# A change to a kernel

A Trainium2 kernel in raw Bass. Each change is traced through the code before it is run; then its result is given, and at the end why.

## The inputs

From the reference program:

~~~python
kernel_name = 'mk_flamingo_gated_d4_seqx_r8_2cd954'
~~~

The reference program's inputs, by name, type and shape:

~~~text
x: float32 [32, 64, 256]
ctx_2048: float32 [32, 64, 256]
mask_BxS2_bk0: bool [32, 64]
g_xattn: float32 [4]
g_ffn: float32 [4]
L0_ffn_gate_w: float32 [8, 256]
L0_ffn_w1: float32 [8, 256, 176]
L0_ffn_w3: float32 [8, 256, 176]
L0_ffn_w2: float32 [8, 176, 256]
L0_ffn_sw1: float32 [256, 352]
L0_ffn_sw3: float32 [256, 352]
L0_ffn_sw2: float32 [352, 256]
L1_xattn_Wq: float32 [256, 256]
L1_xattn_Wg: float32 [256, 256]
L1_xattn_bg: float32 [256]
L1_xattn_Wkv: float32 [512, 256]
L1_xattn_Wo: float32 [256, 256]
L1_ffn_router_w: float32 [8, 256]
L1_ffn_gate_w: float32 [8, 512, 256]
L1_ffn_up_w: float32 [8, 512, 256]
L1_ffn_down_w: float32 [8, 256, 512]
L2_xattn_Wq: float32 [256, 256]
L2_xattn_Wk: float32 [64, 256]
L2_xattn_Wv: float32 [64, 256]
L2_xattn_Wfc: float32 [256, 256]
L2_xattn_bfc: float32 [256]
L2_ffn_W1: float32 [7, 256, 256]
L2_ffn_Wg: float32 [7, 256, 256]
L2_ffn_W2: float32 [7, 256, 256]
L2_ffn_Ws1: float32 [256, 256]
L2_ffn_Wsg: float32 [256, 256]
L2_ffn_Ws2: float32 [256, 256]
L2_ffn_gate_w: float32 [256, 7]
L2_ffn_gate_b: float32 [7]
L2_ffn_biases: float32 [7]
L3_xattn_decay: float32 []
L3_xattn_W_in: float32 [256, 256]
L3_xattn_b_in: float32 [256]
L3_xattn_W_out: float32 [256, 256]
L3_xattn_b_out: float32 [256]
L3_xattn_gamma: float32 [256]
L3_xattn_beta: float32 [256]
L3_ffn_w1: float32 [1024, 256]
L3_ffn_w2: float32 [256, 1024]
~~~

## The kernel

This version passes the check below. Parts that the changes do not touch are left out, as marked.

~~~python
from contextlib import ExitStack
import numpy as np
import concourse.bass as bass
from concourse import mybir
ACT = mybir.ActivationFunctionType
ALU = mybir.AluOpType
AX = mybir.AxisListType
F32 = mybir.dt.float32
F32R = mybir.dt.float32r
BF16 = mybir.dt.bfloat16
F16 = mybir.dt.float16
I32 = mybir.dt.int32
# ... lines 13 to 15 left out
P = 128
D = 256
DC = D // P
BATCH, SEQ = 32, 64
TOK = BATCH * SEQ
TILES = TOK // P
BT = 4
BLK = BT * P
BLOCKS = TILES // BT
LN_EPS = 1e-5
QUANT_EPS = 1e-5
MAGIC = 1.5 * 2.0 ** 23
# ... lines 28 to 40 left out
def build_program(nc, io):
    ctx = ExitStack()
    with ctx:
# ... lines 44 to 49 left out
        X = sb("resid", [P, TILES, D])
        ident = sb("ident", [P, P])
# ... lines 52 to 57 left out
        xn = sb("xn", [P, BT, D])
# ... lines 59 to 61 left out
        ln_rstd = sb("ln_rstd", [P, TILES])
        xhi_at = nc.sbuf_base
# ... lines 64 to 68 left out
        ctx_sb = sb("ctx_sb", [P, BT, D])
# ... lines 70 to 80 left out
        bank = [ctx.enter_context(nc.psum_tensor(f"bank{i}", [P, 512], F32)) for i in range(8)]
        def over(name, base, at, shape, dt=F32):
            return nc.alloc_sbuf_tensor_at(name, shape, dt, offset=base + 4 * at)
# ... lines 84 to 109 left out
        class Phase:
            def __init__(self, prefix, count):
                self.all = [sem(f"{prefix}_{i}") for i in range(count)]
# ... lines 113 to 118 left out
        early, late = Phase("early", 28), Phase("late", 32)
# ... lines 120 to 131 left out
        weight.loaded, weight.turned, weight.ready = sems("weight", "loaded turned ready")
# ... lines 133 to 151 left out
        def setup_gpsimd(pool):
            pool.memset(ident[:, :], 0.0).then_inc(const_set, 1)
            pool.memset(ones[:, :], 1.0).then_inc(const_set, 1)
            pool.memset(neg_half[:, :], -0.5).then_inc(const_set, 1)
            pool.memset(magic[:, :], MAGIC).then_inc(const_set, 1)
# ... lines 157 to 160 left out
            pool.tensor_copy(identb[:, :], ident[:, :]).then_inc(ident_set, 1)
# ... lines 162 to 168 left out
        norm_sems = sems("norm", "stat rstd xn tp hi lo")
        def next_stat(dve, t):
            dve.bn_stats(flat(ln_stat[:, ds(t, 1), :]), x_tile(t)).then_inc(norm_sems[0], 1)
        def make_norm(sublayer, parts=None, split=None, turn=0):
            n = Names()
            n.stat, n.rstd, n.xn, n.tp, n.hi, n.lo = norm_sems
# ... lines 175 to 184 left out
            def gpsimd_rstd(pool, i):
# ... lines 186 to 188 left out
                pool.tensor_tensor(ln_rstd[:, tiles], ln_ve[:, tiles], neg_half[:, tiles], ALU.pow).then_inc(n.rstd, BT - 1)
# ... lines 190 to 193 left out
            def gpsimd_pair(pool, c):
# ... lines 195 to 197 left out
                pool.tensor_tensor(ln_rstd[:, tiles], ln_ve[:, tiles], neg_half[:, tiles], ALU.pow).then_inc(n.rstd, 1)
            def vector_tile(dve, t, k, into):
# ... lines 200 to 204 left out
                dve.tensor_scalar(into, x_tile(t), flat(ln_mv[:, ds(t, 1), 0:1]), ln_rstd[:, ds(t, 1)],
                                  ALU.subtract, ALU.mult).then_inc(n.xn, 1)
# ... lines 207 to 215 left out
            def tensor(pe, i, tiles=xn, at=0):
                for c in range(DC):
                    for k in range(BT):
                        if c == 0:
                            pe.wait_ge(n.xn, (n.first + i) * BT + k + 1)
# ... lines 221 to 245 left out
            def gpsimd(pool):
                pool.memset(of_row, 0.0).then_inc(scan.masks, 1)
                for h in range(2):
                    pool.wait_ge(scan.masks, 1 + h)
                    pool.affine_select(out=of_row, in_=of_row, compare_op=ALU.not_equal, fill=1.0,
                                       base=1 - SEQ * (h + 1), pattern=[[1, SEQ]], channel_multiplier=1).then_inc(scan.masks, 1)
# ... lines 252 to 283 left out
        RING = 4
# ... lines 285 to 292 left out
        def layer0_attention(before, done):
# ... lines 294 to 299 left out
            low_max, bias, total, inv, scale = lay(RING), lay(2), lay(RING), lay(2), lay(2)
# ... lines 301 to 317 left out
            def gpsimd(pool):
                flat_same = allowed.rearrange("h t (b j) -> h t b j", b=2)
                pool.memset(allowed, 1.0).then_inc(s.same, 1)
                pool.memset(half_of, 1.0).then_inc(s.same, 1)
                pool.wait_ge(s.same, 2)
                pool.affine_select(out=flat_same, in_=flat_same, compare_op=ALU.is_equal, fill=0.0, base=0,
                                   pattern=[[0, TILES], [-1, 2], [0, SEQ]], channel_multiplier=1).then_inc(s.same, 1)
                by_half = half_of.rearrange("h (b j) -> h b j", b=2)
                pool.affine_select(out=by_half, in_=by_half, compare_op=ALU.is_equal, fill=0.0, base=0,
                                   pattern=[[-1, 2], [0, SEQ]], channel_multiplier=1).then_inc(s.same, 1)
                for i in range(BLOCKS):
                    pool.wait_ge(norm.stat, (i + 1) * 2 * BT)
                    norm.gpsimd_rstd(pool, i)
# ... lines 331 to 335 left out
            def scalar(act):
                scalar_in(act, 0, 0)
                def step(t, k):
                    j = k % 2
                    if inside(t - 2):
# ... lines 341 to 343 left out
                        act.activation(probT[:, j, :], TURN[j][:, 0:P], ACT.Copy, scale=gates[:, 0:1]).then_inc(s.probT, 1)
# ... lines 345 to 359 left out
            def vector(dve):
# ... lines 361 to 378 left out
                def step(t, k):
# ... lines 380 to 391 left out
                    if inside(t):
                        dve.wait_ge(s.soft, t * SOFT + 1)
                        dve.tensor_scalar(bias[:, j:j + 1], low_max[:, k:k + 1], D ** -0.5, None, ALU.mult).then_inc(s.soft, 1)
                    if inside(t - 2):
                        dve.wait_ge(s.sums, t * 2 - 3)
                        dve.scalar_tensor_tensor(scale[:, j:j + 1], low_max[:, k2:k2 + 1], BARRED / 16, inv[:, j:j + 1], ALU.is_lt, ALU.mult).then_inc(s.sums, 1)
                        dve.wait_ge(s.out, t - 1)
                        dve.wait_ge(s.sums, t * 2 - 2)
                        dve.scalar_tensor_tensor(x_tile(t - 2), OUT[j][:, 0:D], scale[:, j:j + 1], x_tile(t - 2), ALU.mult, ALU.add).then_inc(done, 1)
# ... lines 401 to 414 left out
            def tensor(pe):
                tensor_in(pe, 0, 0)
                def step(t, k):
# ... lines 418 to 430 left out
                    if inside(t - 1):
                        hold(pe, s.exp, t)
                        pe.transpose(TURN[1 - j][:, 0:P], prob[:, 1 - j, :], ident[:, :]).then_inc(s.probT_ps, 1)
# ... lines 434 to 469 left out
            def gpsimd(pool):
                pool.memset(earlier, 1.0).then_inc(r.zeroed, 1)
                pool.wait_ge(r.zeroed, use * 2 + 1)
                pool.affine_select(out=earlier, in_=earlier, compare_op=ALU.is_gt, fill=0.0, base=0,
                                   pattern=[[1, E], [-1, E]], channel_multiplier=0).then_inc(r.zeroed, 1)
# ... lines 475 to 520 left out
        whole_sems = sems("whole", "raw size total chain ternary tern shifted w_tp w up relu once prod peak pair rate turned "
                            "wholeT down acc")
        tern_raw = sems("tern_raw", "0 1 2")
        def make_ternary():
            w = Names()
            E, I = 8, 512
# ... lines 527 to 572 left out
            def vector(dve, i, op):
                m, h, x = w.OPS[op]
                n = expert(i)
                to, src = half(w.tern[:, n], i, m, h), half(raw_m[slot_of[i]], i, m, h)
                if x == 0:
                    dve.tensor_scalar(to, src, below[:, m, n:n + 1], None, ALU.is_lt).then_inc(below_there, 1)
                else:
                    dve.wait_ge(below_there, 6 * i + 2 * m + h + 1)
                    dve.scalar_tensor_tensor(to, src, above[:, m, n:n + 1], to, ALU.is_gt, ALU.subtract).then_inc(tern, 1)
# ... lines 582 to 633 left out
        IN_RING, OUT_RING, AHEAD_IN = 7, 4, 4
# ... lines 635 to 651 left out
        def make_sorter(E, K, NT, EACH, use, gate, router, small, lay, p, rows, columns, biased, everywhere=False, in_slots=False):
# ... lines 653 to 660 left out
            tiles_of, first, end, by_rank = lay(E), lay(E), lay(E), lay(E)
# ... lines 662 to 871 left out
        def sorted_experts(name, sublayer, split, turn, gate, before, done, g, experts, top, inner, shared_inner, router_args, at,
                           load_shared, load_routed, steps_at, beside):
            E, K, I, SI, NT = experts, top, inner, shared_inner, g.NT
# ... lines 875 to 930 left out
            value, index = small(K, TILES), small(K, TILES, dt=U32)
            tiles_of, first, end = small(E), small(E), small(E)
# ... lines 933 to 948 left out
            through = (xn, ctx_sb)
# ... lines 950 to 955 left out
            def scalar_norm(act, i):
                act.wait_ge(p.shift, i + 1)
                if i >= 2:
                    act.wait_ge(p.kept[i % 2], 16 * (i // 2))
                for k in range(BT):
                    t = i * BT + k
                    act.activation(through[i % 2][:, k, :], X[:, t, :], ACT.Identity, scale=ln_rstd[:, t:t + 1],
                                   bias=shift[:, t:t + 1]).then_inc(norm.xn, 1)
            def vector_shift(dve, i):
                tiles = slice(i * BT, (i + 1) * BT)
                dve.wait_ge(norm.rstd, sublayer * TILES + (i + 1) * BT)
                dve.scalar_tensor_tensor(shift[:, tiles], ln_mv[:, tiles, 0], -1.0, ln_rstd[:, tiles], ALU.mult, ALU.mult).then_inc(p.shift, 1)
# ... lines 968 to 995 left out
            def sync(sp):
                def keep(i):
                    sp.wait_ge(norm.xn, (norm.first + i) * BT + BT)
                    sp.dma_start(g.tokens.rearrange("(i k p) d -> i p k d", k=BT, p=P)[i], through[i % 2][:, :, :]).then_inc(p.kept[i % 2], 16)
# ... lines 1000 to 1038 left out
            def gpsimd(pool):
# ... lines 1040 to 1082 left out
                for j in range(NT):
                    pool.wait_ge(s.lo, j + 1)
                    if j == 0:
                        pool.sem_clear(late.range)
# ... lines 1087 to 1089 left out
            def scalar(act):
# ... lines 1091 to 1117 left out
                for j in range(NT + 2):
# ... lines 1119 to 1131 left out
                    if j >= 2:
# ... lines 1133 to 1136 left out
                        act.activation(y_out[:, i % OUT_RING, :], bank[6 + i % 2][:, 0:D], ACT.Copy,
                                       scale=got[:, i % IN_RING, D + 1:D + 2]).then_inc(s.out, 1)
# ... lines 1139 to 1180 left out
            def vector_places(dve):
# ... lines 1182 to 1193 left out
                dve.tensor_copy(index, value).then_inc(p.where, 1)
# ... lines 1195 to 1325 left out
            def tensor(pe):
# ... lines 1327 to 1355 left out
                for j in range(NT + 2):
# ... lines 1357 to 1369 left out
                    if 1 <= j <= NT:
# ... lines 1371 to 1374 left out
                        for c in range(DC):
                            if c == 0:
                                beside.tensor(pe, j, bank[4 + i % 2])
                            tp = pe.transpose(bank[4 + i % 2][0:KR, c * P:(c + 1) * P], act32[:, i % 2, c * KR:(c + 1) * KR], ident[:, :])
# ... lines 1379 to 1394 left out
        def layer0_experts(before, done):
# ... lines 1396 to 1435 left out
            beside.scale = ternary.beside_scale
# ... lines 1437 to 1439 left out
        def layer1_attention(before, done):
# ... lines 1441 to 1456 left out
            bias_rows = ctx_sb[0:3, 0, :]
# ... lines 1458 to 1462 left out
            (
                s.mask, s.ones, s.in_ps, s.inT, s.keyq_ps, s.val_ps, s.neg, s.grown, s.keyq, s.values,
                s.gate, s.sum_ps, s.sum, s.num, s.den, s.att, s.attT_ps, s.attT, s.out, s.part, s.parts
            ) = late.of("mask ones in_ps inT keyq_ps val_ps neg grown keyq values gate sum_ps sum num den att "
                     "attT_ps attT out part parts")
            was = count_weights(loaded=16 * 5, turned=4, ready=DC * 4)
# ... lines 1469 to 1482 left out
            def sync(sp):
                for t in range(RING - 1, TILES):
                    if t >= RING:
                        load_context(sp, (t,))
                    if t == RING - 1:
                        sp.wait_ge(weight.turned, was.turned + 4)
# ... lines 1489 to 1493 left out
            def gpsimd(pool):
                v = head_mask[:, 0:P].rearrange("p (h j) -> p h j", h=HC)
                pool.memset(head_mask[:, :], 1.0).then_inc(s.mask, 1)
                pool.wait_ge(s.mask, 1)
                for half, (base, sign) in enumerate(((0, 1), (HD - 1, -1))):
                    if half:
                        pool.wait_ge(s.mask, 3)
                    pool.affine_select(out=v, in_=v, compare_op=ALU.is_ge, fill=0.0, base=base,
                                       pattern=[[-sign * HD, HC], [0, HD]], channel_multiplier=sign).then_inc(s.mask, 1)
                    pool.affine_select(out=head_mask[:, P:AUG], in_=head_mask[:, P:AUG], compare_op=ALU.is_ge, fill=0.0, base=base,
                                       pattern=[[-sign * HD, HC]], channel_multiplier=sign).then_inc(s.mask, 1)
                pool.wait_ge(*before)
                for c in range(PAIRS):
                    layer0_tail.combined(pool, 2 * c + 2)
                    if c == PAIRS - 1:
                        pool.sem_clear(early.range)
                    norm.gpsimd_pair(pool, c)
# ... lines 1511 to 1513 left out
            def scalar(act):
                for j, (_, w, _, n) in enumerate(weights):
                    act.wait_ge(weight.turned, was.turned + j + 1)
# ... lines 1517 to 1520 left out
                def step(t, k):
# ... lines 1522 to 1531 left out
                    if inside(t):
                        act.wait_ge(s.keyq_ps, t + 1)
                        act.activation(neg[:, j, :], KEYQ[:, :], ACT.Relu, scale=-1.0).then_inc(s.neg, 1)
                        act.wait_ge(s.neg, t + 1)
                        act.activation(grown[:, j, :], neg[:, j, :], ACT.Exp, scale=-1.0).then_inc(s.grown, 1)
                        act.wait_ge(s.val_ps, t + 1)
                        act.activation(values[:, j, :, 0:P], VAL[:, 0:D].rearrange("p (c e) -> p c e", c=DC), ACT.Copy).then_inc(s.values, 1)
                        act.activation(gate[:, j, :], VAL[:, D:2 * D], ACT.Tanh, scale=0.5).then_inc(s.gate, 1)
                every_tile(act, step)
            def vector_norm(dve, t, k):
                norm.vector_tile(dve, t, k, xn[:, k, :])
            def vector_bias(dve):
# ... lines 1544 to 1552 left out
                link(dve.tensor_scalar(bias_parts, bias_part[:, 0, :], ident[0:3, 0:1], None, ALU.mult))
                link(dve.scalar_tensor_tensor(bias_parts, bias_part[:, 1, :], ident[0:3, 1:2], bias_parts, ALU.mult, ALU.add))
                dve.scalar_tensor_tensor(bias_parts, bias_part[:, 2, :], ident[0:3, 2:3], bias_parts, ALU.mult, ALU.add).then_inc(s.parts, 1)
            def vector(dve):
# ... lines 1557 to 1565 left out
                def step(t, k):
# ... lines 1567 to 1576 left out
                    if inside(t - 1):
                        dve.wait_ge(s.sum_ps, t)
                        for b in range(2):
                            dve.tensor_tensor(summary[:, 1 - j, b], SUM[b][:, 0:DC * AUG].rearrange("p (c a) -> p c a", c=DC),
                                              head_mask[:, :].unsqueeze(1).to_broadcast([P, DC, AUG]), ALU.mult).then_inc(s.sum, 1)
# ... lines 1582 to 1608 left out
            def tensor_in(pe, t, k):
                hold(pe, ctx_here[k], t // RING * 16 + 16 if isinstance(t, int) else (t - k) * (16 // RING) + 16)
                hold(pe, norm.xn, norm.first * BT + t + 1)
                for c in range(DC):
                    pe.transpose(IN[:, c * P:(c + 1) * P], xn[:, k, c * P:(c + 1) * P], ident[:, :])
                for c in range(DC):
                    tp = pe.transpose(IN[:, D + c * P:D + (c + 1) * P], ctx_in[:, k, c * P:(c + 1) * P], ident[:, :])
                tp.then_inc(s.in_ps, 1)
            def tensor(pe):
                pe.wait_ge(weight.loaded, was.loaded + 16 * 5)
                for j, (_, _, a0, n) in enumerate(weights):
                    for c in range(DC):
                        for a in range(n):
                            at = (c * n + a) * P
                            tp = pe.transpose(bank[j + at // 512][:, at % 512:at % 512 + P], raw_w[:, a0 + a, c * P:(c + 1) * P], ident[:, :])
                    tp.then_inc(weight.turned, 1)
# ... lines 1625 to 1630 left out
                def step(t, k):
# ... lines 1632 to 1662 left out
                    if inside(t - 1):
                        hold(pe, s.sum, t * 2)
# ... lines 1665 to 1676 left out
                        if t == 0:
                            pe.wait_ge(s.parts, 2)
                        pe.matmul(VAL[:, D:2 * D], ones_b, bias_parts, start=False, stop=True).then_inc(s.val_ps, 1)
                    if inside(t - 1):
                        hold(pe, s.att, t)
                        if not isinstance(t, int) or t >= 2:
                            hold(pe, done, before[1] + t - 1)
                        for c in range(DC):
                            tp = pe.transpose(OUT[:, c * P:(c + 1) * P], attended[:, 1 - j, c * P:(c + 1) * P], ident[:, :])
                        tp.then_inc(s.attT_ps, 1)
# ... lines 1687 to 1693 stand in the diff
            n.first = use * BLOCKS
            peak, rate = lay(BT), lay(TILES)
            n.step = lay(TILES)
            shifted = scratch.rearrange("p (j k d) -> p j k d", j=2, k=BT)
            def vector(dve, norm, i, tiles):
                g = n.first + i
                block = slice(i * BT, (i + 1) * BT)
                dve.wait_ge(norm.xn, (norm.first + i) * BT + BT)
                dve.tensor_reduce(peak, tiles[:, :, :], AX.X, ALU.max, apply_absolute_value=True).then_inc(n.chain, 1)
                dve.wait_ge(n.chain, g * 2 + 1)
                dve.tensor_scalar(n.step[:, block], peak, QUANT_EPS, 1.0 / 127, ALU.max, ALU.mult).then_inc(n.chain, 1)
                dve.wait_ge(n.chain, g * 2 + 2)
                dve.reciprocal(rate[:, block], n.step[:, block]).then_inc(n.scale, 1)
                dve.wait_ge(n.scale, g + 1)
                if use == 0 and i in POOL_BLOCKS:
                    return
                if i >= 2:
                    dve.wait_ge(n.tp, g - 1)
                for k in range(BT):
                    dve.tensor_scalar(shifted[:, i % 2, k, :], tiles[:, k, :], rate[:, i * BT + k:i * BT + k + 1], MAGIC,
                                      ALU.mult, ALU.add).then_inc(n.shifted, 1)
# ... lines 1715 to 1736 stand in the diff
        layer2_early, layer1_tail = Names(), Names()
        layer2_weights, layer2_entry = Names(), Names()
        def layer1_experts(before, done):
            E, K, I = 8, 2, 512
            IC = I // P
            NT = K * TILES + E - 1
            MAT, EACH = ternary.MAT, 3 * ternary.MAT
            ROW = D // 2 + 1
            GATE, UP, DOWN = 0, 1, 2
            FIRST_ROWS, LEAD = 8, 14
# ... lines 1747 to 1755 left out
            (
                s.raw, s.size, s.total, s.chain, s.gate, s.tern, s.shifted, s.w_tp, s.w, s.up, s.relu, s.once,
                s.prod, s.peak, s.pair, s.rate, s.turned, s.wholeT, s.down, s.acc1
# ... lines 1759 to 1777 left out
            xT = over("f1_xT", xhi_at, 0, [P, 2, DC, BLK])
            rounded = over("f1_rounded", xhi_at, 2048, [P, 2, BT, D])
            row_out = over("f1_row_out", xhi_at, 4096, [P, 2, BT, ROW])
            columns = [over(f"f1_columns{k}", xhi_at, 5136 + k * TILES * NT, [P, TILES, 2, NT], F16)[:, :, :, :] for k in range(K)]
            xq = over("f1_xq", xhi_at, 0, [P, 2, DC, P], BF16)
            relu = over("f1_relu", xhi_at, 256, [P, 2, I])
            once = over("f1_once", xhi_at, 1280, [P, 2, I])
            prod = over("f1_prod", xhi_at, 2304, [P, 4, I])
            shifted = over("f1_shifted", xhi_at, 4352, [P, 2, I])
            wholeT = over("f1_wholeT", xhi_at, 5376, [P, 2, I], BF16)
            y_out = over("f1_y", xhi_at, 5888, [P, OUT_RING, D])
# ... lines 1789 to 1793 left out
            through = (xn, ctx_sb)
# ... lines 1795 to 1802 left out
            after.up = after.relu = after.peak = after.wholeT = after.down = after.shifted = after.turned = NT
# ... lines 1804 to 1816 left out
            def gpsimd(pool):
                pool.wait_ge(*before)
                pool.sem_clear(late.range)
                router.gpsimd(pool)
                norm.gpsimd_stats(pool)
                pool.wait_ge(p.slots, 1)
                for i in range(2):
                    pool.wait_ge(p.kept[i], 16 * 2)
                def gather(j):
                    if j >= FLIGHT:
                        pool.wait_ge(sent[j % FLIGHT], sent_up_to(j - FLIGHT))
                    pool.indirect_dma_start(got[:, j, :], None, tokens,
                                            bass.IndirectOffsetOnAxis(ap=sorter.token[:, j:j + 1], axis=0)).then_inc(sent[j % FLIGHT], 16)
                for j in range(LEAD):
                    if j >= FIRST_ROWS:
                        pool.wait_ge(s.up, j - FIRST_ROWS + 1)
                    gather(j)
                for j in range(LEAD, NT):
                    pool.wait_ge(s.up, j - LEAD + 1)
                    gather(j)
                for j in range(NT - FLIGHT, NT):
                    pool.wait_ge(s.stored[j % FLIGHT], stored_up_to(j))
# ... lines 1839 to 1847 left out
            def scalar_norm(act, i):
                act.wait_ge(p.shift, i + 1)
                if i >= 2:
                    act.wait_ge(norm.tp, (norm.first_tp + i - 1) * DC)
                    act.wait_ge(p.rounded, (i - 1) * BT)
                for k in range(BT):
                    t = i * BT + k
                    act.activation(through[i % 2][:, k, :], X[:, t, :], ACT.Identity, scale=ln_rstd[:, t:t + 1],
                                   bias=shift[:, t:t + 1]).then_inc(norm.xn, 1)
# ... lines 1857 to 1875 left out
            def scalar_shift(act, j):
                act.wait_ge(s.rate, j // 2 + 1)
                if j >= 2:
                    act.wait_ge(s.turned, j - 1)
                act.activation(shifted[:, j % 2, :], prod[:, j % 4, :], ACT.Copy, scale=rate[:, j:j + 1], bias=MAGIC).then_inc(s.shifted, 1)
            def scalar_back(act, j):
                act.wait_ge(s.turned, j + 1)
                if j >= 2:
                    act.wait_ge(s.down, j - 1)
                act.activation(wholeT[:, j % 2, :], bank[5 + j % 2][:, :], ACT.Copy, bias=-MAGIC).then_inc(s.wholeT, 1)
            def scalar_out(act, j):
# ... lines 1887 to 1890 left out
                act.activation(y_out[:, j % OUT_RING, :], bank[7][:, 0:D], ACT.Copy, scale=out_scale[:, j:j + 1]).then_inc(s.out, 1)
# ... lines 1892 to 1921 left out
            def vector_shift(dve, i):
                tiles = slice(i * BT, (i + 1) * BT)
                dve.wait_ge(norm.rstd, 3 * TILES + (i + 1) * BT)
                dve.scalar_tensor_tensor(shift[:, tiles], ln_mv[:, tiles, 0], -1.0, ln_rstd[:, tiles], ALU.mult, ALU.mult).then_inc(p.shift, 1)
# ... lines 1926 to 1929 left out
            def vector_rows(dve, i):
                link = sorter.link()
                tiles = slice(i * BT, (i + 1) * BT)
                dve.wait_ge(norm.xn, (norm.first + i) * BT + BT)
                link(dve.tensor_reduce(peak_x, through[i % 2][:, :, :], AX.X, ALU.max, apply_absolute_value=True))
# ... lines 1935 to 1941 left out
                for k in range(BT):
                    dve.tensor_scalar(rounded[:, i % 2, k, :], through[i % 2][:, k, :], rate_x[:, i * BT + k:i * BT + k + 1], MAGIC,
                                      ALU.mult, ALU.add).then_inc(p.rounded, 1)
                dve.wait_ge(p.rounded, (i + 1) * BT)
                dve.tensor_scalar(row_out[:, i % 2, :, 0:D // 2].bitcast(BF16), rounded[:, i % 2, :, :], MAGIC, None, ALU.subtract).then_inc(p.rowed, 1)
# ... lines 1947 to 1965 left out
            def vector_tile(dve, link, j):
# ... lines 1967 to 1972 left out
                if j >= 4:
                    dve.wait_ge(s.shifted, j - 3)
# ... lines 1975 to 1985 left out
            def vector(dve):
                dve.wait_ge(*before)
                norm.vector_means(dve)
                sorter.vector_tables(dve)
                for i in range(BLOCKS):
                    vector_shift(dve, i)
                    if i == 0:
                        vector_weights(dve)
                for i in range(BLOCKS):
                    vector_rows(dve, i)
                sorter.vector_choose(dve)
                sorter.vector_places(dve)
                for k in range(K):
                    sorter.vector_hot(dve, k)
                sorter.vector_which(dve)
                sorter.vector_slots(dve)
                sorter.vector_pay(dve)
                vector_scales(dve)
                link = linker(dve, s.chain, chain0)
                for j in range(NT):
                    vector_tile(dve, link, j)
                assert after.chain == chain0 + link.count[0]
                dve.wait_ge(s.out, NT)
                layer2_early.vector(dve)
                dve.sem_inc(done, TILES)
# ... lines 2011 to 2052 left out
            def tensor_turn(pe, j):
                pe.wait_ge(s.shifted, j + 1)
                if j >= 2:
                    pe.wait_ge(s.wholeT, j - 1)
                for c in range(IC):
                    tp = pe.transpose(bank[5 + j % 2][:, c * P:(c + 1) * P], shifted[:, j % 2, c * P:(c + 1) * P], ident[:, :])
                tp.then_inc(s.turned, 1)
# ... lines 2060 to 2068 left out
            def tensor(pe):
                pe.wait_ge(*before)
                router.tensor_weights(pe)
                for i in range(BLOCKS + 2):
                    if i < BLOCKS:
                        norm.tensor(pe, i, through[i % 2], i % 2 * DC)
# ... lines 2075 to 2106 left out
        def layer2_attention(before, done):
# ... lines 2108 to 2133 left out
            bias = lay(D)
# ... lines 2135 to 2173 left out
            def early_vector(dve):
# ... lines 2175 to 2180 left out
                dve.tensor_scalar(bias, raw_b, gates[:, 2:3], None, ALU.mult).then_inc(s.bias, 1)
# ... lines 2182 to 2196 left out
            def gpsimd(pool):
# ... lines 2198 to 2208 left out
                def biased(h):
                    for e in range(PT):
                        t = h * PT + e
                        pool.wait_ge(norm.xn, norm.first * BT + t + 1)
                        pool.tensor_tensor(x_tile(t), x_tile(t), bias, ALU.add).then_inc(s.biased, 1)
# ... lines 2214 to 2233 left out
                pool.wait_ge(s.bias, 1)
# ... lines 2235 to 2299 left out
            def scalar(act):
# ... lines 2301 to 2305 left out
                act.wait_ge(weight.turned, was.turned + 1)
# ... lines 2307 to 2320 left out
                def step(i, x):
                    if inside(i, x, UNITS):
                        act.wait_ge(s.shifted, i * ROUND + x + 1)
                        act.activation(prob[:, x % 2, :], score[:, x % 2, :], ACT.Exp, scale=HD ** -0.5).then_inc(s.exp, 1)
# ... lines 2325 to 2340 left out
            def vector(dve):
# ... lines 2342 to 2349 left out
                def step(i, x):
# ... lines 2351 to 2353 left out
                    if inside(i, x, UNITS):
# ... lines 2355 to 2361 left out
                        dve.tensor_tensor(score[:, x % 2, :].rearrange("p (g k) -> p g k", g=GROUPS), got,
                                          top[:, x % 2, :].unsqueeze(2).to_broadcast([P, GROUPS, SEQ]), ALU.subtract).then_inc(s.shifted, 1)
# ... lines 2364 to 2449 left out
            def tensor(pe):
# ... lines 2451 to 2461 left out
                tp.then_inc(weight.turned, 1)
# ... lines 2463 to 2515 left out
        def layer2_experts(before, done):
            E, K, I = 7, 3, 256
# ... lines 2518 to 2579 left out
            through = (xn, ctx_sb)
# ... lines 2581 to 2624 left out
            pooled, state = (summary_rows[:, 3 * D + n * DC * BATCH:3 * D + (n + 1) * DC * BATCH].rearrange("p (c b) -> p c b", c=DC) for n in range(2))
# ... lines 2626 to 2636 left out
            def scalar_summary(act):
                act.wait_ge(weight.turned, was_m.turned + 1)
# ... lines 2639 to 2643 left out
                act.activation(flat(pooled), POOLED_T[:, 0:DC * BATCH], ACT.Copy).then_inc(m.kept, 1)
# ... lines 2645 to 2648 left out
            def tensor_summary(pe):
# ... lines 2650 to 2654 left out
                tp.then_inc(weight.turned, 1)
# ... lines 2656 to 2686 left out
            def sync_tokens(sp, i):
                sp.wait_ge(norm.xn, (norm.first + i) * BT + BT)
                sp.dma_start(tokens.rearrange("(i k p) d -> i p k d", k=BT, p=P)[i], through[i % 2][:, :, :]).then_inc(p.kept[i % 2], 16)
# ... lines 2690 to 2697 left out
            def entry_deviations(pool, g):
# ... lines 2699 to 2702 left out
                pool.tensor_tensor(ln_rstd[:, tiles], ln_ve[:, tiles], neg_half[:, tiles], ALU.pow).then_inc(norm.rstd, tiles.stop - tiles.start - 1)
            def entry_shift(dve, g):
                tiles = GROUPS[g]
                dve.wait_ge(norm.rstd, norm.all_there - TILES + tiles.stop)
                dve.scalar_tensor_tensor(shift[:, tiles], ln_mv[:, tiles, 0], -1.0, ln_rstd[:, tiles], ALU.mult, ALU.mult).then_inc(p.shift, 1)
            def entry_tensor(pe, i, c):
# ... lines 2709 to 2712 left out
                for k in range(BT):
                    if c == 0:
                        pe.wait_ge(norm.xn, (norm.first + i) * BT + k + 1)
                    tp = pe.transpose(ENTRY[i][c][:, k * P:(k + 1) * P], through[i % 2][:, k, c * P:(c + 1) * P], ident[:, :])
                tp.then_inc(norm.tp, 1)
            def entry_high(act, i, c):
# ... lines 2719 to 2721 left out
                act.activation(flat(xhi[:, c:c + 1, ds(i * BLK, BLK)]), ENTRY[i][c][:, :], ACT.Copy).then_inc(norm.hi, 1)
            def entry_low(dve, i, c):
                dve.wait_ge(norm.hi, (norm.first_tp + i) * DC + c + 1)
                dve.tensor_tensor(flat(xlo[:, c:c + 1, ds(i * BLK, BLK)]), ENTRY[i][c][:, :],
                                  flat(xhi[:, c:c + 1, ds(i * BLK, BLK)]).bitcast(F32), ALU.subtract).then_inc(norm.lo, 1)
# ... lines 2727 to 2732 left out
            def entry_norm(act, t):
# ... lines 2734 to 2737 left out
                act.activation(through[i % 2][:, k, :], X[:, t, :], ACT.Identity, scale=ln_rstd[:, t:t + 1],
                               bias=shift[:, t:t + 1]).then_inc(norm.xn, 1)
# ... lines 2740 to 2751 left out
            def gpsimd(pool):
                pool.wait_ge(*before)
                pool.sem_clear(late.range)
                entry_deviations(pool, 2)
                pool.wait_ge(p.shift, len(GROUPS))
                entry_shared_low(pool)
                router.gpsimd(pool)
                pool.wait_ge(p.slots, 2)
                for i in range(2):
                    pool.wait_ge(p.kept[i], 16 * 2)
                def gather(j):
                    if j >= FLIGHT:
                        pool.wait_ge(sent[j % FLIGHT], sent_up_to(j - FLIGHT))
                    if j >= GATHERS:
                        pool.wait_ge(s.in_ps, j - GATHERS + 1)
                    pool.indirect_dma_start(got[:, j % GATHERS, :], None, tokens,
                                            bass.IndirectOffsetOnAxis(ap=sorter.token[:, j:j + 1], axis=0)).then_inc(sent[j % FLIGHT], 16)
                for j in range(GATHERS):
                    gather(j)
                for j in range(NT):
                    pool.wait_ge(s.out, j + 1)
                    pool.indirect_dma_start(outputs, bass.IndirectOffsetOnAxis(ap=sorter.dest[:, j:j + 1], axis=0),
                                            y_out[:, j % OUT_RING, :], None).then_inc(gone[j % FLIGHT], 16)
                    if j + GATHERS < NT:
                        gather(j + GATHERS)
# ... lines 2777 to 2846 left out
            def scalar_shared(act, b):
                act.wait_ge(p.down, (b + 1) * IC)
                for h in range(2):
                    act.activation(whole_y(b, h), bank[4 + h][:, :], ACT.Copy, scale=GATE).then_inc(p.copied, 1)
# ... lines 2851 to 2925 left out
            def tensor_in(pe, j):
# ... lines 2927 to 2929 left out
                for c in range(DC):
                    tp = pe.transpose(bank[j % 2][:, c * P:(c + 1) * P], got[:, j % GATHERS, c * P:(c + 1) * P], ident[:, :])
                tp.then_inc(s.in_ps, 1)
            def tensor(pe):
# ... lines 2934 to 2964 left out
                for j in range(NT + 2):
# ... lines 2966 to 2978 left out
                    if 1 <= j <= NT:
# ... lines 2980 to 2985 left out
                        for c in range(IC):
                            tp = pe.transpose(bank[4 + i % 2][:, c * P:(c + 1) * P], act32[:, i % 2, c * P:(c + 1) * P], ident[:, :])
# ... lines 2988 to 3004 left out
        def make_whole_weights():
            w = Names()
            I = 1024
# ... lines 3008 to 3050 left out
            def vector_op(m, op):
                def step(dve):
                    link, v = links[0], raw_m[:, m, :]
                    if op == 0:
                        link(dve.tensor_scalar(v, v, per_mean[:, m:m + 1], MAGIC, ALU.mult, ALU.add))
                    elif op == 1:
                        link(dve.tensor_scalar(tern[:, m, :], v, MAGIC, -1.0, ALU.subtract, ALU.max))
# ... lines 3058 to 3079 left out
        def layer3_attention(before, done):
# ... lines 3081 to 3089 left out
            passed = over("a3_passed", xhi_at, 0, [P, BT, D])
            SUM_BLOCKS, OUT_BLOCKS = (0,), (0, 1)
            MOMENTS = 2 * BT + 3
# ... lines 3093 to 3105 left out
            ) = late.of("masks spread normed set stat rstd affine offset scaled moment moment_again")
            layer3_offsets.moment_again, layer3_offsets.moments, layer3_offsets.blocks = s.moment_again, MOMENTS, OUT_BLOCKS
            was = count_weights(loaded=16 * 2, turned=0, ready=0)
# ... lines 3109 to 3120 left out
            def gpsimd(pool):
                pool.memset(spread, 0.0).then_inc(s.masks, 1)
                pool.wait_ge(s.masks, 1)
                at = spread.rearrange("r k (h t) -> r k h t", h=2)
                pool.affine_select(out=at, in_=at, compare_op=ALU.not_equal, fill=1.0, base=0,
                                   pattern=[[2, TILES], [1, 2], [0, SEQ]], channel_multiplier=-1).then_inc(s.masks, 1)
                for i in range(BLOCKS):
                    if i in SUM_BLOCKS:
                        pool.wait_ge(s.moment, (SUM_BLOCKS.index(i) + 1) * MOMENTS)
                    else:
                        pool.wait_ge(norm.stat, STATS + (i + 1) * 2 * BT)
                    norm.gpsimd_rstd(pool, i)
                pool.wait_ge(*before)
                pool.wait_ge(s.affine, 2 + BLOCKS)
                def block(i):
                    pool.wait_ge(s.normed, i * BT + BT)
                    tiles = X[:, ds(i * BT, BT), :]
                    pool.tensor_tensor(tiles, tiles, offset.unsqueeze(1).to_broadcast([P, BT, D]), ALU.add).then_inc(s.offset, 1)
                    hold(pool, s.stat, i * 2 * BT + 2 * BT)
                    at = ds(i * BT, BT)
                    pool.tensor_scalar(var_eps[:, at], mean_var[:, at, 1], LN_EPS, 1.0, ALU.add, ALU.mult).then_inc(s.rstd, 1)
                    hold(pool, s.rstd, i * 2 + 1)
                    pool.tensor_tensor(rstd[:, at], var_eps[:, at], neg_half[:, 0:BT], ALU.pow).then_inc(s.rstd, 1)
                for i in range(BLOCKS):
                    block(i)
            def scalar(act):
                def norm_block(i):
                    act.wait_ge(s.affine, 3 + i)
                    act.wait_ge(s.set, 2 * i + 2)
                    for t in range(i * BT, (i + 1) * BT):
                        act.activation(y(t), X[:, t, :], ACT.Identity, scale=ln_rstd[:, t:t + 1], bias=shift[:, t:t + 1]).then_inc(s.normed, 1)
                def moments(i, n, here, count, signal):
                    first, tiles = n * MOMENTS, slice(i * BT, (i + 1) * BT)
# ... lines 3154 to 3156 left out
                    act.wait_ge(signal, first + BT)
                    act.activation(minus_mean, total, ACT.Copy, scale=-1.0 / D).then_inc(signal, 1)
                    act.activation(ln_mv[:, tiles, 0], total, ACT.Copy, scale=1.0 / D).then_inc(signal, 1)
                    act.wait_ge(signal, first + BT + 1)
                    for k in range(BT):
                        act.activation(passed[:, k, :], X[:, i * BT + k, :], ACT.Square, bias=minus_mean[:, k:k + 1],
                                       accum_out=square_sum[:, k:k + 1]).then_inc(signal, 1)
                    act.wait_ge(signal, first + 2 * BT + 2)
                    act.activation(ln_mv[:, tiles, 1], square_sum, ACT.Copy, scale=1.0 / D).then_inc(signal, 1)
# ... lines 3166 to 3172 left out
            def vector(dve):
                def sums(i):
                    for k in range(BT):
                        t = i * BT + k
                        dve.wait_ge(s.spread, t // 2 + 1)
                        dve.bn_stats(stat[:, t, :], y(t)).then_inc(s.stat, 1)
                    for k in range(BT):
                        t = i * BT + k
                        dve.wait_ge(s.stat, i * 2 * BT + k + 1)
                        dve.bn_aggr(mean_var[:, t, :], stat[:, t, :]).then_inc(s.stat, 1)
                def outputs(i):
                    dve.wait_ge(s.rstd, i * 2 + 2)
                    dve.wait_ge(s.offset, i + 1)
                    dve.wait_ge(s.affine, 2)
                    for k in range(BT):
                        t = i * BT + k
                        dve.scalar_tensor_tensor(y(t), y(t), mean_var[:, t, 0:1], gain, ALU.subtract, ALU.mult).then_inc(s.scaled, 1)
                    for k in range(BT):
                        t = i * BT + k
                        dve.wait_ge(s.scaled, t + 1)
                        dve.scalar_tensor_tensor(X[:, t, :], y(t), rstd[:, t:t + 1], X[:, t, :], ALU.mult, ALU.add).then_inc(done, 1)
                    if i in OUT_BLOCKS:
                        dve.sem_inc(norm.stat, 2 * BT)
                        return
                    for k in range(BT):
                        dve.wait_ge(done, before[1] + i * BT + k + 1)
                        next_stat(dve, i * BT + k)
                    for k in range(BT):
                        dve.wait_ge(norm.stat, 7 * 2 * TILES + i * 2 * BT + k + 1)
                        dve.bn_aggr(ln_mv[:, i * BT + k, :], ln_stat[:, i * BT + k, :]).then_inc(norm.stat, 1)
                between(dve, TILES + 2)
                sums(0)
                sums(1)
                outputs(0)
                for i in range(2, BLOCKS):
                    sums(i)
                    outputs(i - 1)
                for i in range(BLOCKS - 2):
                    layer3_offsets.vector(dve, i)
                outputs(BLOCKS - 1)
                layer3_offsets.vector(dve, BLOCKS - 2)
            def between(dve, x):
# ... lines 3215 to 3222 left out
                if k == 2 and 0 < i <= BLOCKS:
                    tiles = slice((i - 1) * BT, i * BT)
                    dve.wait_ge(norm.rstd, norm.all_there - TILES + i * BT)
                    dve.scalar_tensor_tensor(shift[:, tiles], ln_mv[:, tiles, 0], -1.0, ln_rstd[:, tiles], ALU.mult, ALU.mult).then_inc(s.affine, 1)
# ... lines 3227 to 3244 left out
        def layer3_experts(before, done):
            I = 1024
# ... lines 3247 to 3253 left out
            norm = make_norm(7)
            gelu_scale, shift = lay(TILES), lay(TILES)
            hidden, shifted, wholeT = lay(2, I), lay(2, I), lay(2, I, dt=BF16)
            xqT = lay(DC, TOK, dt=BF16)
            quant = make_quant(0, lay, flat(shifted), xqT)
            peak, unit, rate, out_scale = lay(2), lay(2), lay(2), lay(BT)
            s = Names()
            (
                s.raw, s.size, s.total, s.chain, s.ternary, s.tern, s.shifted, s.w_tp, s.w, s.up, s.relu, s.once,
                s.prod, s.peak, s.pair, s.rate, s.turned, s.wholeT, s.down, s.acc
# ... lines 3264 to 3270 stand in the diff
                    sp.dma_start(block_of(io["out"], i), X[:, ds(i * BT, BT), :]).then_inc(stored, 16)
                sp.wait_ge(stored, 16 * BLOCKS)
            def gpsimd(pool):
                for i in range(BLOCKS):
                    if i in layer3_offsets.blocks:
                        pool.wait_ge(layer3_offsets.moment_again, (layer3_offsets.blocks.index(i) + 1) * layer3_offsets.moments)
                    else:
# ... lines 3278 to 3291 stand in the diff
                dve.wait_ge(norm.rstd, norm.all_there - TILES + (i + 1) * BT)
                dve.scalar_tensor_tensor(shift[:, tiles], ln_mv[:, tiles, 0], -1.0, ln_rstd[:, tiles], ALU.mult, ALU.mult).then_inc(s.chain, 1)
            layer3_offsets.vector = vector_offset
            def scalar_gelu(act, T, k):
                act.wait_ge(s.up, was.up + T + 1)
                act.wait_ge(s.shifted, was.shifted + T - 1)
                for h in range(2):
                    act.activation(hidden[:, k % 2, h * HALF:(h + 1) * HALF], bank[2 * (k % 2) + h][:, :], ACT.Gelu,
                                   scale=gelu_scale[:, ds(T, 1)]).then_inc(s.relu, 1)
            def scalar_back(act, T, k):
                act.wait_ge(s.turned, was.turned + T + 1)
                for h in range(2):
                    act.activation(wholeT[:, k % 2, h * HALF:(h + 1) * HALF], bank[4 + h][:, :], ACT.Copy, bias=-MAGIC).then_inc(s.wholeT, 1)
# ... lines 3305 to 3310 left out
            def vector_shift(dve, T, k):
# ... lines 3312 to 3316 left out
                hold(dve, s.turned, was.turned + T - 1)
                dve.tensor_scalar(shifted[:, k % 2, :], hidden[:, k % 2, :], rate[:, j], MAGIC, ALU.mult, ALU.add).then_inc(s.shifted, 1)
# ... lines 3319 to 3330 left out
            def tensor_turn(pe, T, k):
                hold(pe, s.shifted, was.shifted + T + 1)
                hold(pe, s.wholeT, was.wholeT + T * 2)
                for c in range(IC):
                    tp = pe.transpose(bank[4 + c // 4][:, c % 4 * P:(c % 4 + 1) * P], shifted[:, k % 2, c * P:(c + 1) * P], ident[:, :])
                tp.then_inc(s.turned, 1)
            def tensor_down(pe, T, k):
                hold(pe, s.wholeT, was.wholeT + T * 2 + 2)
                hold(pe, s.acc, was.acc + T - 1)
                for c in range(IC):
                    mm = pe.matmul(bank[6 + k % 2][:, 0:D], wholeT[:, k % 2, c * P:(c + 1) * P], down_w[:, c, :],
                                   start=c == 0, stop=c == IC - 1)
                mm.then_inc(s.down, 1)
            def over_blocks(eng, step):
                step(0, True)
                with eng.Fori(1, BLOCKS - 1) as i:
# ... lines 3347 to 3358 stand in the diff
                act.wait_ge(s.scaled, BLOCKS)
                def step(i, more):
                    for k in range(BT):
                        T = i * BT + k
                        if k + 2 < BT or more:
                            scalar_gelu(act, T + 2, k)
                        scalar_back(act, T, k)
                over_blocks(act, step)
            def vector(dve):
# ... lines 3368 to 3374 stand in the diff
                vector_peak(dve, 0, 0)
                dve.wait_ge(quant.tp, quant.first + BLOCKS)
                vector_shift(dve, 0, 0)
                def step(i, more):
                    for k in range(BT):
                        T = i * BT + k
                        if k + 1 < BT or more:
                            vector_peak(dve, T + 1, k + 1)
                        if k >= 2 or not isinstance(i, int) or i:
                            vector_back(dve, T - 2, (k - 2) % BT)
                        if k + 1 < BT or more:
                            vector_shift(dve, T + 1, k + 1)
                over_blocks(dve, step)
                for k in range(BT - 2, BT):
                    vector_back(dve, TILES - BT + k, k)
                dve.wait_ge(s.acc, was.acc + TILES)
                dve.sem_inc(done, TILES)
            def tensor(pe):
                for i in range(BLOCKS):
                    quant.tensor(pe, i)
                    if i < 2:
                        pe.wait_ge(s.w, was.w + 4)
                        pe.wait_ge(quant.turned, (quant.first + 1) * DC)
                        tensor_up(pe, i, i)
                pe.wait_ge(quant.turned, (quant.first + BLOCKS) * DC)
                def step(i, more):
                    for k in range(BT):
                        T = i * BT + k
# ... lines 3403 to 3469 left out
~~~

## The check

Each version is built for the chip and then run in the instruction-level simulator with its race detector on. The run must end, and the outputs must be finite and agree with the reference within bounds. A version can fail by a data race, a semaphore race, a deadlock, NaN or inf, wrong values, a read of memory that it has not written, or a refusal by the build. The simulator fills memory that was never written with NaN and refuses most reads of bytes that still belong to an earlier tile.

## Change 1, to the kernel above

~~~diff
--- before.py
+++ after.py
@@ -1687,7 +1687,7 @@
                 every_tile(pe, step)
             return sync, gpsimd, scalar, vector, tensor
         quant_sems = sems("quant", "chain scale shifted tp turned")
-        POOL_BLOCKS = (2, 3)
+        POOL_BLOCKS = (1,)
         def make_quant(use, lay, scratch, dst):
             n = Names()
             n.chain, n.scale, n.shifted, n.tp, n.turned = quant_sems
@@ -1715,22 +1715,25 @@
             def gpsimd(pool, i, tiles):
                 g = n.first + i
                 pool.wait_ge(n.scale, g + 1)
-                pool.wait_ge(n.tp, g - 1)
+                if i >= 2:
+                    pool.wait_ge(n.tp, g - 1)
                 for k in range(BT):
                     pool.tensor_scalar(shifted[:, i % 2, k, :], tiles[:, k, :], rate[:, i * BT + k:i * BT + k + 1], MAGIC,
                                        ALU.mult, ALU.add).then_inc(n.shifted, 1)
             def tensor(pe, i):
                 pe.wait_ge(n.shifted, (n.first + i) * BT + BT)
-                if i:
-                    pe.wait_ge(n.turned, (n.first + i) * DC)
+                if i >= 2:
+                    pe.wait_ge(n.turned, (n.first + i - 1) * DC)
                 for c in range(DC):
                     for k in range(BT):
-                        tp = pe.transpose(bank[6 + c][:, k * P:(k + 1) * P], shifted[:, i % 2, k, c * P:(c + 1) * P], ident[:, :])
+                        tp = pe.transpose(turn_bank(i, c)[:, k * P:(k + 1) * P], shifted[:, i % 2, k, c * P:(c + 1) * P], ident[:, :])
                 tp.then_inc(n.tp, 1)
             def scalar(act, i):
                 act.wait_ge(n.tp, n.first + i + 1)
                 for c in range(DC):
-                    act.activation(dst[:, c, i * BLK:(i + 1) * BLK], bank[6 + c][:, :], ACT.Copy, bias=-MAGIC).then_inc(n.turned, 1)
+                    act.activation(dst[:, c, i * BLK:(i + 1) * BLK], turn_bank(i, c)[:, :], ACT.Copy, bias=-MAGIC).then_inc(n.turned, 1)
+            def turn_bank(i, c):
+                return bank[(4 if i % 2 else 6) + c]
             n.vector, n.gpsimd, n.scalar, n.tensor = vector, gpsimd, scalar, tensor
             return n
         whole_used = Names()
@@ -3264,7 +3267,8 @@
             ) = whole_sems
             was = whole_used
             stored, s.scaled = sem("stored"), sem("gelu_scaled")
-            through = (xn, ctx_sb)
+            spare = over("f3_through", xhi_at, BT * D, [P, 2, BT, D])
+            through = (xn, ctx_sb, spare[:, 0], spare[:, 1])
             def sync(sp):
                 with sp.Fori(0, BLOCKS) as i:
                     sp.wait_ge(s.acc, was.acc + i * BT + BT)
@@ -3278,14 +3282,12 @@
                         pool.wait_ge(norm.stat, 7 * 2 * TILES + (i + 1) * 2 * BT)
                     norm.gpsimd_rstd(pool, i)
                 for i in POOL_BLOCKS:
-                    quant.gpsimd(pool, i, through[i % 2])
+                    quant.gpsimd(pool, i, through[i])
             def scalar_norm(act, i):
                 act.wait_ge(s.chain, was.chain + weights.CHAIN + i + 1)
-                if i >= 2:
-                    act.wait_ge(quant.shifted, (quant.first + i - 1) * BT)
                 for k in range(BT):
                     t = i * BT + k
-                    act.activation(through[i % 2][:, k, :], X[:, t, :], ACT.Identity, scale=ln_rstd[:, t:t + 1],
+                    act.activation(through[i][:, k, :], X[:, t, :], ACT.Identity, scale=ln_rstd[:, t:t + 1],
                                    bias=shift[:, t:t + 1]).then_inc(norm.xn, 1)
             def vector_offset(dve, i):
                 tiles = slice(i * BT, (i + 1) * BT)
@@ -3347,12 +3349,10 @@
                     step(i, True)
                 step(BLOCKS - 1, False)
             def scalar(act):
-                for i in range(2):
+                for i in range(BLOCKS):
                     scalar_norm(act, i)
                 for i in range(BLOCKS):
                     quant.scalar(act, i)
-                    if i + 2 < BLOCKS:
-                        scalar_norm(act, i + 2)
                     if i < 2:
                         act.wait_ge(s.scaled, 1)
                         scalar_gelu(act, i, i)
@@ -3368,7 +3368,7 @@
                 dve.wait_ge(*before)
                 for i in range(BLOCKS):
                     tiles = slice(i * BT, (i + 1) * BT)
-                    quant.vector(dve, norm, i, through[i % 2])
+                    quant.vector(dve, norm, i, through[i])
                     dve.tensor_scalar(gelu_scale[:, tiles], quant.step[:, tiles], weights.mean[:, UP:UP + 1], None, ALU.mult).then_inc(s.scaled, 1)
                     if i == 0:
                         vector_offset(dve, BLOCKS - 1)
~~~

### Trace

1. The hunks, in order.
 - `POOL_BLOCKS` goes from (2, 3) to (1,). GpSimd shifts block 1; VectorE shifts blocks 0, 2, 3. Semaphore `n.shifted`, buffer `shifted` slots 0 and 1.
 - `gpsimd` of the quantizer: the wait on `n.tp` applies only for i >= 2.
 - `tensor` and `scalar` of the quantizer: `turn_bank(i, c)` gives banks 6, 7 for even i and 4, 5 for odd i. The wait on `n.turned` becomes (first + i - 1) * DC from i = 2.
 - `spare`: [P, 2, 4, 256] F32 at `xhi_at` plus 1024 words; `through` has four entries.
 - `scalar_norm`: the wait on `quant.shifted` goes; it writes `through[i]`.
 - ScalarE runs four `scalar_norm` calls first, then the evacuations.
 - `quant.vector` reads `through[i]`.

2. Constants: TILES = 16, BT = 4, BLOCKS = 4, DC = 2. `make_quant(0, ...)` sets `n.first = use * BLOCKS` = 0, so g = i.

3. `spare` bytes. It covers words 1024 to 3071 from `xhi_at`. `passed` of layer 3 covers words 0 to 1023, so the two are disjoint. Where `lay` puts `shifted`, `xqT` and the rest is left out, as is the place of `y(t)`; nothing printed shows an overlap. The first writer of `spare` is `act.activation(through[i][:, k, :], ...)`, and its reader waits `dve.wait_ge(norm.xn, (norm.first + i) * BT + BT)`. The new buffer is written before it is read.

4. Can the four `scalar_norm` calls lock up? They need `s.chain` from `vector_offset` of blocks 0 to 3. Blocks 0, 1 and 2 come from layer 3 attention (`layer3_offsets.vector(dve, BLOCKS - 2)` last). Block 3 is issued after `quant.vector(0)`, which needs only `norm.xn` of block 0, and ScalarE produces that before it waits for block 3. The `norm.rstd` that block 3 needs comes from `norm.gpsimd_rstd(pool, i)`, and all four of those precede `quant.gpsimd`. No cycle closes here. The removed wait on `quant.shifted` protected the two-way reuse of `through`; with four separate buffers no block is overwritten in this pass.

5. PSUM banks. PE runs block 0 into 6, 7, then waits `s.w` at was + 4 and `quant.turned` at 2, then does `tensor_up(pe, 0, 0)`, whose outputs ScalarE reads from banks 0 and 1. Block 1 goes into 4, 5. Whoever used these banks earlier is in lines partly left out. Block 2 goes into 6, 7 after `n.turned` >= 2, which is block 0 evacuated. Block 3 goes into 4, 5 after `n.turned` >= 4, which is block 1 evacuated. ScalarE evacuates in order with two increments a block, so these counts are exact. `tensor_turn` uses banks 4, 5 only after `pe.wait_ge(quant.turned, (quant.first + BLOCKS) * DC)` = 8. The bank exchange holds.

6. GpSimd's operands: it reads `through[1]` = `ctx_sb` and `rate[:, 4:8]`, and writes `shifted[:, 1]`, all in SBUF. The Trainium skill's PSUM page bars GpSimd from PSUM only, so the operands are legal. `pool.wait_ge(n.scale, 2)` orders the read of `rate`, and VectorE's own reduction over block 1 comes before that. With i = 1, slot 1 has had no earlier use in this quantizer, so skipping the wait on `n.tp` is consistent with the vector branch.

7. Now `n.shifted`. The increments are four by VectorE for block 0, four by GpSimd for block 1, four by VectorE for block 2 and four by VectorE for block 3. PE waits for 4, 8, 12 and 16: `pe.wait_ge(n.shifted, (n.first + i) * BT + BT)`. Is GpSimd's block 1 forced before VectorE's block 2?
 - VectorE at i = 1: after `dve.reciprocal(...).then_inc(n.scale, 1)` and its wait, it returns, since 1 is in `POOL_BLOCKS`. Then comes `gelu_scale`, then i = 2.
 - VectorE at i = 2: `norm.xn` for block 2, `n.chain` at 5 and 6, `n.scale` at 3, then `if i >= 2: dve.wait_ge(n.tp, g - 1)`, which is `n.tp` >= 1.
 - `n.tp` = 1 says only that PE transposed block 0. PE reached it with `n.shifted` >= 4 from VectorE's block 0.
 - `norm.xn` for block 2 comes from ScalarE, whose only wait is now `s.chain`. The old wait on `quant.shifted` applied to a reused buffer and is gone.
 None of these waits refers to GpSimd's block 1.

8. Was the previous split ordered? VectorE did 0 and 1, GpSimd did 2 and 3. GpSimd's block 2 waited `n.scale` >= 3, which VectorE increments after issuing block 1's shifts. The Trainium skill's TensorE page calls DVE strict FIFO, and the VectorE page has the next instruction start after the pipeline empties, so the one handover from VectorE to GpSimd was carried by `n.scale`. The new split hands over twice. VectorE to GpSimd (0 to 1) is still carried by `n.scale` >= 2. GpSimd to VectorE (1 to 2) has nothing.

9. A concrete run. VectorE finishes block 0: `n.shifted` = 4. PE transposes it: `n.tp` = 1. VectorE sets `n.scale` = 2 and GpSimd starts four shifts, each of 256 words per partition. VectorE goes on to reduce block 2, sets `n.scale` = 3, passes `n.tp` >= 1 and issues four shifts into slot 0. If GpSimd has done two and VectorE two, `n.shifted` = 8 and PE's wait for block 1 passes, although `shifted[:, 1, 2:4]` is not yet written. PE would then read slot 1 beside GpSimd's write.

10. Could timing hide it? GpSimd has a lead of one VectorE reduction of 1024 words per partition, and the two engines may also lock each other out of the shared port pair. On a favourable schedule GpSimd ends first and the numbers are right. The ordering is still absent: the wait at 8 can be met by increments of either engine, which is a property of the program and not of the timing. Later, VectorE's block 3 waits `n.tp` >= 2, which rests on that same wait, so the write of slot 1 would be exposed as well.

11. Ranking. The certain finding is that two engines increment `n.shifted` unordered while PE waits for 8 on it. The data race on slot 1 is a consequence of the same missing edge and shows itself through that wait. Wrong values would need an unlucky schedule. Banks, `spare` and the longer ScalarE prologue close on what is printed. The forecast is that the race detector rejects the version over the semaphore `n.shifted`, between GpSimd's block 1 and VectorE's block 2.

Verdict before the run: it fails with a semaphore race (chance of passing: 4 in 100).

### Result

The version failed with a semaphore race.

~~~text
SemaphoreRace: PE (I-22479) waits for semaphore $246 quant_shifted >= 8, which can be met by Pool (I-2308) (incremented it to 5), Pool (I-2309) (incremented it to 6), Pool (I-2310) (incremented it to 7), Pool (I-2311) (incremented it to 8) and also by Pool (I-2308) (incremented it to 5), Pool (I-2309) (incremented it to 6), Pool (I-2310) (incremented it to 7), DVE (I-9521) (incremented it to 9): on hardware the wait may pass after either.
~~~

## Trying a fix

Steps 7 and 9 found it: PE's `quant_shifted >= 8` can be met by Pool's increments to 5, 6, 7 plus the DVE's, reported as 9, in place of Pool's 8. VectorE needs a wait for `g * BT`, 8 at block 2, before its shifts.

~~~diff
--- before.py
+++ after.py
@@ -1710,4 +1710,5 @@
                 if i >= 2:
                     dve.wait_ge(n.tp, g - 1)
+                    dve.wait_ge(n.shifted, g * BT)
                 for k in range(BT):
                     dve.tensor_scalar(shifted[:, i % 2, k, :], tiles[:, k, :], rate[:, i * BT + k:i * BT + k + 1], MAGIC,
~~~

At block 2 VectorE waits for 8, which only its own four increments and GpSimd's four can supply, so its later increments follow all that PE counts. At block 3 the count is 12, its own. GpSimd needs only `n.scale` at 2 and the normalization inputs issued earlier, so no cycle closes. The risk left is a second fault: the unprinted owners of `spare`'s bytes or of banks 4 and 5. Chance of passing: 85 in 100.

The patched version passed the check.

The run confirms that the added wait cures the race in the simulator (the patched version was not run on a chip). `spare` and banks 4 and 5, about whose left-out owners the try guessed, passed together with it. The patch gives up the overlap of VectorE's block 2 shifts with GpSimd's block 1 shifts. The forecast's "the count is 12, its own" is false: four of the 12 are GpSimd's. No other printed place needs mending.

## Why change 1 failed

An increment that a counting wait does not count is safe when it is ordered after the wait, or after the increments that the wait counted. This rule is settled from the tools' source.

Before the change GpSimd came last: its block 2 waited `pool.wait_ge(n.scale, g + 1)`, 3, which VectorE raises after its block 1 shifts.

A chip could be harmed too (not run): by the code, PE could transpose part of `shifted[:, 1]` before GpSimd writes it.

The trace in hindsight. Step 7 decided it. Step 9's sum, 4 + 2 + 2 = 8, is sound; the message shows 4 + 3 + 1.

Step 10 is false in "a lead of one VectorE reduction": after `n.scale` reaches 2, VectorE also issues the `gelu_scale` scaling, the `n.step` scaling and the reciprocal before block 2's shifts. Step 8 relies on the next instruction starting after the pipeline empties; the Trainium skill's VectorE page adds that one not held starts earlier.

Steps 3 and 5 left doubts on left-out lines, `lay` and earlier users of banks 4 and 5. The patched version passed with `spare` and `turn_bank` unchanged, which settles them for the simulator. Step 10's exposed slot 1 at block 3 is closed there as well: `n.tp` at 2 now follows all four of GpSimd's shifts.

To carry over. When work is redistributed between two engines that increment one counting semaphore, check each handover in both directions: an increment beyond a waited count is safe when it is ordered after that wait or after the increments that it counts; or give each engine its own semaphore.
